# A change to a kernel

A Trainium2 kernel in raw Bass. Each change is traced through the code before it is run; then its result is given, and at the end why.

## The inputs

The reference program's inputs, by name, type and shape:

~~~text
L0_attn_x: float32 [1, 4096, 256]
L0_attn_ln_w: float32 [256]
L0_attn_ln_b: float32 [256]
L0_attn_W_in: float32 [256, 768]
L0_attn_conv_w: float32 [384, 3]
L0_attn_A: float32 [16, 16]
L0_attn_Bm: float32 [16, 384]
L0_attn_Cm: float32 [384, 16]
L0_attn_W_out: float32 [384, 256]
L0_ffn_sim_matrix: float32 [256, 16]
L0_ffn_gates: float32 [16]
L0_ffn_q_proj: float32 [16, 256, 128]
L0_ffn_k_proj: float32 [16, 256, 128]
L0_ffn_v_proj: float32 [16, 256, 128]
L0_ffn_o_proj: float32 [16, 128, 256]
L0_c: float32 [1, 256]
L0_wmod: float32 [256, 1536]
~~~

## The kernel

This version passes the check below. Parts that the changes do not touch are left out, as marked.

~~~python
from contextlib import ExitStack
import concourse.bass as bass
from concourse import mybir
F32 = mybir.dt.float32
F32R = mybir.dt.float32r
ALU = mybir.AluOpType
ACT = mybir.ActivationFunctionType
AX_X = mybir.AxisListType.X
def adaln_block_kernel(nc, x, ln_w, ln_b, w_in, conv_w, a_mat, a_mat_t, bm_t, cm_t, w_out,
                       sim, gates, q_proj, k_proj, v_proj, o_proj, cond, wmod, out):
    P = 128
    N, C = x.shape
    KC = C // P
    INNER = w_in.shape[1] // 2
    FI = INNER // P
    S = a_mat.shape[0]
    TAPS = conv_w.shape[1]
    E, _, H = q_proj.shape
    BT = 512
    TT = BT // P
    NB = N // BT
# ... lines 22 to 25 left out
    assert NB * S == P and NB % 2 == 0 and NB >= 4 and FI == 3 and KC == 2 and TT == 4 and E == 16
    assert H == P
    GT = BT * S // P
    SCAN = BT.bit_length() - 1
    X2_COLS = TT * C
    x2_dram = nc.dram_tensor("x2_scratch", (N, C), F32).ap()
# ... lines 32 to 37 left out
    def upto(i, p, per, k=0):
        return i * (2 * per) + (p * per + k)
    def wait(eng, sem, value):
        if not isinstance(value, int) or value > 0:
            eng.wait_ge(sem, value)
# ... lines 43 to 51 left out
        def wait(self):
            self.eng.wait_ge(self.sem, self.base + self.n)
# ... lines 54 to 64 left out
    with ExitStack() as whole:
# ... lines 66 to 75 left out
        modv = sb("modv", [P, 6, C])
# ... lines 77 to 79 left out
        ps = whole.enter_context(nc.psum_tensor("ps", [P, 8, 512], F32))
        memory = sb("memory", [P, 11 * C * TT + 768])
# ... lines 82 to 99 left out
        xt = carve([TT, C])
        hb = carve([TT, C])
        sg = carve([FI, BT])
        n2 = carve([TT, C], at=2 * X2_COLS)
        ht = carve([KC, BT], at=3 * X2_COLS)
        h2 = carve([TT, C])
        x2 = carve([TT, C])
        gy = carve([FI, BT])
        h2t = carve([KC, BT])
        wmod_at = taken[0]
        data = carve([FI, BT + TAPS - 1])
        cv = carve([FI, BT])
        wmod_ld = carve([KC, 6 * C], at=wmod_at)
# ... lines 113 to 117 left out
        w_third = carve([KC, 3, H], at=6 * X2_COLS + FI * BT)
# ... lines 119 to 136 left out
        powers = sb("powers", [P, SCAN, pad + P])
# ... lines 138 to 143 left out
        col_inv = sb("col_inv", [P, E])
        half_e = sb("half_e", [P, E])
        wout = sb("wout", [P, FI, C])
# ... lines 147 to 152 left out
        cw = sb("cw", [P, FI, TAPS])
        bmt = sb("bmt", [P, FI, S])
# ... lines 155 to 191 left out
        w_lo_ready = sem("w_lo_ready")
# ... lines 193 to 199 left out
        col_inv_ready = sem("col_inv_ready")
# ... lines 201 to 205 left out
        col_ss = sem("col_ss")
# ... lines 207 to 217 left out
        proj_evac = sem("proj_evac")
# ... lines 219 to 225 left out
        bu_ready = sem("bu_ready")
# ... lines 227 to 231 left out
        scan_add = sem("scan_add")
# ... lines 233 to 239 left out
        out_mm = sem("out_mm")
# ... lines 241 to 248 left out
        h2t_ready = sem("h2t_ready")
# ... lines 250 to 270 left out
        MOE_BANKS, QK_BANK = 4, 7
# ... lines 272 to 277 left out
        SCAN_AT = {1 + 2 * k: k for k in range(SCAN)}
# ... lines 279 to 290 left out
        with nc.Block() as block:
            @block.sync
            def _(sp):
# ... lines 294 to 309 left out
                for dst, src in params:
                    sp.dma_start(dst, src).then_inc(params_in, 16)
                sp.wait_ge(zeroed, 1)
                for g in range(NB):
                    rows = slice(S * g, S * g + S)
                    sp.dma_start(powers[rows, 0, pad + S * g:pad + S * g + S], a_mat_t).then_inc(a_in, 16)
                    sp.dma_start(powers_t[rows, 0, S * g:S * g + S], a_mat).then_inc(a_in, 16)
                def load_w(e0, e1):
                    for e in range(e0, e1):
                        if e >= W_BUFS:
                            sp.wait_ge(w_lo_ready, e - W_BUFS + 1)
                        for t, proj in enumerate((q_proj, k_proj, v_proj)):
                            sp.dma_start(w_staged[e % W_BUFS][:, :, t], proj[e].rearrange("(k p) h -> p k h", p=P)
                                         ).then_inc(w_in_sem[e % W_BUFS], 16)
# ... lines 324 to 345 left out
                load_w(0, 6)
                x_load(0, 1)
                load_w(6, 9)
# ... lines 349 to 357 stand in the diff
                        x_load(i + 1, p)
                    if ahead >= 1:
                        states_round(*following(i, p))
# ... lines 361 to 363 left out
                    if ahead == 0:
                        for g in range(NB - 1):
                            if g == 0:
                                sp.wait_ge(h2t_ready, NB)
# ... lines 368 to 388 left out
            def _(pool):
# ... lines 390 to 392 left out
                nc.gpsimd.memset(half_e[:], -0.5)
                nc.gpsimd.memset(eps[:], 1e-5)
                nc.gpsimd.memset(ones_f[:], 1.0).then_inc(pool_const, 1)
                pool.wait_ge(pool_const, 1)
                nc.gpsimd.affine_select(out=ident[:], in_=ones_f[:], compare_op=ALU.is_equal, fill=0.0, base=0,
                                        pattern=[[1, P]], channel_multiplier=-1).then_inc(pool_const, 1)
# ... lines 399 to 406 stand in the diff
                    link_a.done(nc.gpsimd.tensor_tensor(var_eps[:, n], mv[:, n, :, 1], eps[:], ALU.add))
                    link_a.wait()
                    nc.gpsimd.tensor_tensor(rs[:, n], var_eps[:, n], minus_half[:], ALU.pow).then_inc(rs_ready, 1)
                def first_norms(i, p):
                    link_a.block(i, p)
                    inv_std(i, p, 0)
                    inv_std(i, p, 1)
                def low_hidden(i, p):
                    pool.wait_ge(ht_ready, upto(i, p, 1, 1))
                    nc.gpsimd.tensor_tensor(xt_lo[1 - p], ht, xt_hi[1 - p].bitcast(F32), ALU.subtract
                                            ).then_inc(ht_lo_ready, 1)
                def second_norm(i, p):
                    link_b.block(i, p)
                    pool.wait_ge(mv2_ready, upto(i, p, 1, 1))
                    link_b.done(nc.gpsimd.tensor_tensor(var_eps[:, 2], mv[:, 2, :, 1], eps[:], ALU.add))
                    link_b.wait()
                    nc.gpsimd.tensor_tensor(rs[:, 2], var_eps[:, 2], minus_half[:], ALU.pow).then_inc(rs2_ready, 1)
                def residual(i, p):
                    pool.wait_ge(n2_ready, upto(i, p, 1, 1))
                    ga = modv[:, 2:3, :].to_broadcast([P, TT, C])
                    nc.gpsimd.tensor_tensor(hb, hb, ga, ALU.mult).then_inc(h_scaled, 1)
                    wait(pool, x2_out, upto(i, p, 16, 0))
                    wait(pool, h2_ready, upto(i, p, 1, 0))
                    pool.wait_ge(h_scaled, upto(i, p, 1, 1))
                    nc.gpsimd.tensor_tensor(x2, xt, hb, ALU.add).then_inc(r_ready, 1)
                def conv_out(i, p):
                    pool.wait_ge(csig_ready, upto(i, p, 1, 1))
                    nc.gpsimd.tensor_tensor(sg, sg, cv, ALU.mult).then_inc(u_ready, 1)
                def row_norms(i, p):
                    pool.wait_ge(sumsq_ready, upto(i, p, 1, 1))
                    wait(pool, w_ready, upto(i, p, 1, 0))
                    apart(pool)
                    link_b.done(nc.gpsimd.tensor_scalar(sumsq[:], sumsq[:], 1e-24, None, ALU.max))
                    link_b.wait()
                    nc.gpsimd.tensor_tensor(inv_norm[:], sumsq[:], minus_half[:], ALU.pow
                                            ).then_inc(inv_norm_ready, 1)
                    pool.wait_ge(h2t_ready, upto(i, p, 1, 1))
# ... lines 444 to 449 stand in the diff
                def pieces(ahead, c, a):
                    if ahead >= 2:
                        first_norms(*a)
                        low_hidden(*a)
                    second_norm(*c)
                    row_norms(*c)
# ... lines 456 to 462 stand in the diff
                slots(pool, slot)
            @block.scalar
            def _(act):
# ... lines 466 to 474 left out
                nc.scalar.copy(modv[:, 3], ps[:, X1, C:2 * C])
                nc.scalar.copy(modv[:, 2], ps[:, X1, 0:C]).then_inc(mod_copied, 1)
                def split_w(e0, e1):
                    for e in range(e0, e1):
                        act.wait_ge(w_in_sem[e % W_BUFS], 16 * 3 * (e // W_BUFS + 1))
                        nc.scalar.copy(w_hi[:, :, e], w_staged[e % W_BUFS]).then_inc(w_hi_ready, 1)
                def hidden(i, p):
                    act.wait_ge(n2_transposed, upto(i, p, 1, 1))
                    wait(act, moe_mm, upto(i, p, STEPS, -2 * STEPS))
                    for k in range(KC):
                        nc.scalar.activation(ht[:, k], ps[:, X1 + k, :], ACT.Identity,
                                             bias=lnb[:, k:k + 1], scale=lnw[:, k:k + 1])
# ... lines 487 to 493 stand in the diff
                        act.wait_ge(mod_mm, 1)
                        nc.scalar.mul(data[:, :, 0:TAPS - 1], ident[:, 0:FI * (TAPS - 1)].rearrange(
                            "p (f j) -> p f j", f=FI), 0.0)
# ... lines 497 to 511 stand in the diff
                    wait(act, bu_mm, upto(i, p, 1, 0))
                    act.wait_ge(ht_lo_ready, upto(i, p, 1, 1))
                    nc.scalar.activation(sg, cv, ACT.Sigmoid).then_inc(csig_ready, 1)
                def bu_store(i, p):
                    act.wait_ge(bu_mm, upto(i, p, 1, 1))
                    wait(act, bu_out, upto(i, p, 16, 0))
                    nc.scalar.copy(bu[:], ps[0:S, X1, :]).then_inc(bu_ready, 1)
                    act.wait_ge(bu_ready, upto(i, p, 1, 1))
                    act.dma_start(bu_dram[bass.ds(i * 2 + p, 1)].rearrange("a (g s) t -> s (a g) t", s=S),
                                  bu[:].rearrange("s (g t) -> s g t", g=NB)).then_inc(bu_out, 16)
                def row_squares(i, p):
                    act.wait_ge(h2_ready, upto(i, p, 1, 1))
                    wait(act, inv_norm_ready, upto(i, p, 1, 0))
                    wait(act, logits_mm, upto(i, p, 1, 0))
                    for t in range(TT):
                        ins = nc.scalar.activation(h2t[:, t // 2, (t % 2) * C:(t % 2 + 1) * C], h2[:, t], ACT.Square,
                                                   accum_out=sumsq[:, t:t + 1])
                    ins.then_inc(sumsq_ready, 1)
                def x_parts(i, p):
                    act.wait_ge(h2_transposed, upto(i, p, 1, 1))
                    act.wait_ge(sumsq_ready, upto(i, p, 1, 1))
                    src = ps[:, X1:X1 + 2, :]
                    nc.scalar.copy(h2t, src)
                    wait(act, moe_mm, upto(i, p, STEPS, -STEPS))
                    if not (isinstance(i, int) and 2 * i + p == NB - 1):
                        act.wait_ge(proj_mm, upto(i, p, 2 * FI, 4 * FI))
                    nc.scalar.copy(xt_hi[p], src).then_inc(h2t_ready, 1)
                def exp(i, p):
                    act.wait_ge(shifted_ready, upto(i, p, 1, 1))
                    nc.scalar.activation(shifted[:], shifted[:], ACT.Exp).then_inc(exp_ready, 1)
# ... lines 542 to 550 left out
                def last_tile(t):
                    tile, cols = NT - TT + t, slice(N - BT + t * P, N - BT + (t + 1) * P)
# ... lines 553 to 558 left out
                        ins.then_inc(k_hi_ready, 1)
                    nc.scalar.copy(qk_st[:, t % 2, 0], ps[:, QK_BANK, 0:P]).then_inc(qk_ready, 1)
                    act.wait_ge(qk_ready, tile + 1)
# ... lines 562 to 568 stand in the diff
                split_w(6, 9)
                def pieces(ahead, c, a, tile):
                    if ahead >= 2:
# ... lines 572 to 578 stand in the diff
                    if ahead >= 2:
                        conv_sigmoid(*a)
                    exp(*c)
                    if ahead >= 2:
# ... lines 583 to 593 stand in the diff
                    else:
                        act.wait_ge(q_in, 16)
                        act.wait_ge(moe_mm, (NB - 1) * STEPS)
# ... lines 597 to 612 left out
            def _(dve):
                link, more = Link(dve, dve_a, DVE_A), Link(dve, dve_b, DVE_B)
                taps = Link(dve, conv_link, TAPS - 2)
                tt, tr, ts = nc.vector.tensor_tensor, nc.vector.tensor_reduce, nc.vector.tensor_scalar
                def split_w(e0, e1):
                    for e in range(e0, e1):
                        dve.wait_ge(w_hi_ready, e + 1)
                        tt(w_lo[:, :, e], w_staged[e % W_BUFS], w_hi[:, :, e].bitcast(F32), ALU.subtract
                           ).then_inc(w_lo_ready, 1)
                def stats(src, n, chain):
                    for t in range(TT):
                        ins = nc.vector.bn_stats(bst[:, n, t], src[:, t])
# ... lines 625 to 630 left out
                def normalize(dst, src, n):
                    for t in range(TT):
                        ins = ts(dst[:, t], src[:, t], mv[:, n, t, 0:1], rs[:, n, t:t + 1], ALU.subtract, ALU.mult)
                    return ins
                def modulate(dst, src, n, first):
                    for t in range(TT):
                        ins = nc.vector.scalar_tensor_tensor(out=dst[:, t], in0=src[:, t], scalar=mv[:, n, t, 0:1],
                                                             in1=modv[:, first], op0=ALU.subtract, op1=ALU.mult)
                    return ins
                def shift(dst, n, second):
                    for t in range(TT):
                        ins = nc.vector.scalar_tensor_tensor(out=dst[:, t], in0=dst[:, t], scalar=rs[:, n, t:t + 1],
                                                             in1=modv[:, second], op0=ALU.mult, op1=ALU.add)
                    return ins
                def norm_piece(n, i, p):
# ... lines 646 to 649 left out
                    elif n == 1:
# ... lines 651 to 653 left out
                    elif n == 2:
# ... lines 655 to 657 left out
                    elif n == 3:
# ... lines 659 to 664 left out
                def conv_piece(j, i, p):
                    if j == 0:
                        taps.block(i, p)
                        dve.wait_ge(proj_evac, upto(i, p, 2 * FI, FI))
                    else:
                        taps.wait()
                    for f in range(FI):
                        ins = nc.vector.scalar_tensor_tensor(out=cv[:, f], in0=data[:, f, j:j + BT],
                                                             scalar=cw[:, f, j:j + 1], in1=cv[:, f],
                                                             op0=ALU.mult, op1=ALU.add)
                    if j < TAPS - 2:
                        taps.done(ins)
                    else:
                        ins.then_inc(conv_ready, 1)
# ... lines 679 to 683 left out
                def scan_step(k, i, p):
                    if k == 0 and isinstance(i, int) and i == 0 and p == 0:
                        dve.wait_ge(scan_in, 16)
                    dve.wait_ge(scan_mm, upto(i, p, SCAN, k + 1))
                    tt(scan_s[(k + 1) % 2][:], scan_s[k % 2][:], ps[:, X0, (k % 2) * GT:(k % 2 + 1) * GT], ALU.add
                       ).then_inc(scan_add, 1)
                def state_parts(i, p):
                    dve.wait_ge(scan_add, upto(i, p, SCAN, SCAN))
                    wait(dve, st_out, upto(i, p, 32, 0))
                    nc.vector.tensor_copy(s_parts[:, 0], scan_s[SCAN % 2][:]).then_inc(s_hi_ready, 1)
                    dve.wait_ge(s_hi_ready, upto(i, p, 1, 1))
                    tt(s_parts[:, 1], scan_s[SCAN % 2][:], s_parts[:, 0].bitcast(F32), ALU.subtract
                       ).then_inc(s_parts_ready, 1)
                def gate_times_y(i, p):
                    dve.wait_ge(y_mm, upto(i, p, 1, 1))
                    dve.wait_ge(proj_evac, upto(i, p, 2 * FI, 2 * FI))
                    tt(gy, gy, ps[:, X0:X0 + FI, :], ALU.mult).then_inc(gy_ready, 1)
                def op(ins):
                    more.done(ins)
                out_ps = ps[:, X0:X0 + 2, :].rearrange("p b (t c) -> p (b t) c", c=C)
                def x2_piece(n, i, p):
                    if n == 0:
                        more.block(i, p)
                        dve.wait_ge(out_mm, upto(i, p, 1, 1))
                        dve.wait_ge(r_ready, upto(i, p, 1, 1))
                        tt(x2, x2, out_ps, ALU.add).then_inc(x2_ready, 1)
                    elif n == 1:
# ... lines 711 to 714 left out
                    elif n == 2:
# ... lines 716 to 720 left out
                    elif n == 3:
# ... lines 722 to 731 left out
                def route_piece(n, i, p):
# ... lines 733 to 740 left out
                    elif n == 1:
# ... lines 742 to 747 left out
                    elif n == 2:
# ... lines 749 to 754 left out
                    elif n == 3:
# ... lines 756 to 759 left out
                    elif n == 4:
# ... lines 761 to 765 left out
                    elif n == 5:
# ... lines 767 to 770 left out
                    elif n == 6:
# ... lines 772 to 775 left out
                    elif n == 7:
# ... lines 777 to 782 left out
                    elif n == 8:
# ... lines 784 to 788 left out
                    elif n == 9:
# ... lines 790 to 797 left out
                def piece(n, kind, c, a, ahead):
                    if kind == "norm" and ahead >= 2:
                        norm_piece(n, *a)
                    elif kind == "conv" and ahead >= 2:
                        conv_piece(n, *a)
                    elif kind == "carry":
                        carry_in(*c)
                    elif kind == "gate":
                        gate_times_y(*c)
                    elif kind == "x2":
                        x2_piece(n, *c)
                    elif kind == "route":
# ... lines 810 to 814 left out
                def pow_copy(k):
                    dve.wait_ge(pow_mm, k)
                    nc.vector.tensor_copy(powers[:, k, pad:], ps[:, QK_BANK, 0:P])
                    nc.vector.tensor_copy(powers_t[:, k % 2], ps[:, QK_BANK, P:2 * P]).then_inc(pow_ready, 1)
# ... lines 819 to 834 left out
                ts(modv[:, 1], ps[:, X0, C:2 * C], 1.0, None, ALU.add)
                nc.vector.tensor_copy(modv[:, 0], ps[:, X0, 0:C])
                nc.vector.tensor_copy(modv[:, 5], ps[:, X2, C:2 * C])
                pre.done(ts(modv[:, 4], ps[:, X2, 0:C], 1.0, None, ALU.add))
# ... lines 839 to 841 left out
                ts(col_inv[:], ps[:, QK_BANK, 0:E], 1e-24, None, ALU.max).then_inc(col_ss, 1)
                norm_piece(2, 0, 0)
                pow_copy(1)
                norm_piece(3, 0, 0)
                pow_copy(2)
# ... lines 847 to 853 stand in the diff
                dve.wait_ge(mod_copied, 1)
                for n, g in enumerate((2, 5)):
                    ins = ts(g_tmp[:, n], modv[:, g], 0.0, 2.0, ALU.is_ge, ALU.mult)
# ... lines 857 to 865 left out
                    ins = nc.vector.scalar_tensor_tensor(out=modv[:, g], in0=modv[:, g], scalar=0.25,
                                                         in1=g_tmp[:, n], op0=ALU.max, op1=ALU.mult)
                ins.then_inc(mod_ready, 1)
# ... lines 869 to 876 stand in the diff
                third = slice(2 * S, 3 * S)
                tt(cm_parts[third, :], cm_ld[third, :], cm_parts[third, :].bitcast(F32), ALU.subtract
                   ).then_inc(parts_ready, 1)
                dve.wait_ge(mod_ready, 1)
                tt(wout[:], wout[:], modv[:, 2:3, :].to_broadcast([P, FI, C]), ALU.mult).then_inc(wout_ready, 1)
                dve.wait_ge(col_inv_ready, 1)
# ... lines 883 to 906 stand in the diff
                    for s in range(STEPS):
                        t, e = divmod(s, E)
                        dve.wait_ge(moe_mm, upto(i, p, STEPS, s + 1))
                        src, w, dst = ps[:, s % MOE_BANKS, 0:H3], w_cur[:, p, t, e:e + 1], acc[:, t % 2]
                        if e == 0:
# ... lines 912 to 916 left out
                            ts(dst, src, w, None, ALU.mult).then_inc(moe_acc, 1)
                        else:
                            dve.wait_ge(moe_acc, upto(i, p, STEPS, s))
                            nc.vector.scalar_tensor_tensor(out=dst, in0=src, scalar=w, in1=dst,
                                                           op0=ALU.mult, op1=ALU.add).then_inc(moe_acc, 1)
                        if ahead:
# ... lines 923 to 925 left out
                            if s in SCAN_AT:
                                scan_step(SCAN_AT[s], *c)
                                if SCAN_AT[s] == SCAN - 1:
# ... lines 929 to 931 left out
                        elif s >= MAX_FROM and (s - MAX_FROM) % 2 == 1 and (s - MAX_FROM) // 2 < MAX_EARLY:
# ... lines 933 to 935 left out
            def _(pe):
# ... lines 937 to 948 left out
                def next_power(k):
                    pe.wait_ge(pow_ready, k)
                    m, mt = powers[:, k - 1, pad:], powers_t[:, (k - 1) % 2]
                    nc.tensor.matmul(ps[:, QK_BANK, 0:P], mt, m, start=True, stop=True)
                    nc.tensor.matmul(ps[:, QK_BANK, P:2 * P], m, mt, start=True, stop=True).then_inc(pow_mm, 1)
                def n2_transposes(i, p):
                    pe.wait_ge(n2_ready, upto(i, p, 1, 1))
                    for k in range(KC):
                        for t in range(TT):
# ... lines 958 to 966 stand in the diff
                    for k in range(KC):
                        for n, (a, b) in enumerate(((win_hi, xt_hi), (win_hi, xt_lo), (win_lo, xt_hi))):
                            ins = nc.tensor.matmul(ps[:, X0 + (f + 2) % 3, :], a[:, k, cols], b[1 - p][:, k, :],
                                                   start=(k == 0 and n == 0), stop=(k == KC - 1 and n == 2))
                    ins.then_inc(proj_mm, 1)
                def input_term(i, p):
                    pe.wait_ge(u_ready, upto(i, p, 1, 1))
                    pe.wait_ge(proj_evac, upto(i, p, 2 * FI, 2 * FI))
                    wait(pe, h2t_ready, upto(i, p, 1, 0))
                    for f in range(FI):
                        ins = nc.tensor.matmul(ps[0:S, X1, :], bmt[:, f, :], sg[:, f, :],
                                               start=(f == 0), stop=(f == FI - 1))
                    ins.then_inc(bu_mm, 1)
                def carry_piece(i, p):
                    pe.wait_ge(w_ready, upto(i, p, 1, 0))
                    pe.wait_ge(s_parts_ready, upto(i, p, 1, 0))
                    nc.tensor.matmul(ps[0:S, X0, P:P + 1], powers[:, 0, pad + P - S:pad + P],
                                     scan_s[SCAN % 2][:, GT - 1:GT], start=True, stop=True).then_inc(carry_mm, 1)
                def scan_piece(k, i, p, first=False):
                    d = 1 << k
                    if k:
                        pe.wait_ge(scan_add, upto(i, p, SCAN, k))
                    elif first:
# ... lines 990 to 992 left out
                    src, dst = scan_s[k % 2], ps[:, X0, (k % 2) * GT:(k % 2 + 1) * GT]
                    if d < GT:
                        nc.tensor.matmul(dst[:, d:GT], pw_m(k), src[:, 0:GT - d], start=True, stop=True)
                        ins = nc.tensor.matmul(dst[:, 0:d], pw_m(k, 1), src[:, GT - d:GT], start=True, stop=True)
                    else:
                        ins = nc.tensor.matmul(dst, pw_m(k, d // GT), src[:], start=True, stop=True)
                    ins.then_inc(scan_mm, 1)
                def y_piece(i, p, ahead):
                    pe.wait_ge(st_in, upto(i, p, 48, 48))
                    pe.wait_ge(bu_ready, upto(i, p, 1, 1))
                    if ahead >= 2:
                        pe.wait_ge(ht_ready, upto(i, p, 1, 2))
                    for f in range(FI):
# ... lines 1006 to 1008 left out
                def out_piece(i, p):
                    pe.wait_ge(gy_ready, upto(i, p, 1, 1))
                    for t in range(TT):
                        dst = ps[:, X0 + t // 2, (t % 2) * C:(t % 2 + 1) * C]
                        for f in range(FI):
                            ins = nc.tensor.matmul(dst, gy[:, f, t * P:(t + 1) * P], wout[:, f, :],
                                                   start=(f == 0), stop=(f == FI - 1))
                    ins.then_inc(out_mm, 1)
                def h2_transposes(i, p):
                    pe.wait_ge(h2_ready, upto(i, p, 1, 1))
                    if not (isinstance(i, int) and 2 * i + p == NB - 1):
                        pe.wait_ge(proj_evac, upto(i, p, 2 * FI, 4 * FI))
# ... lines 1021 to 1025 left out
                def logits_piece(i, p):
                    pe.wait_ge(h2t_ready, upto(i, p, 1, 1))
# ... lines 1028 to 1045 left out
                                     start=True, stop=True).then_inc(max_mm, 1)
                pe.wait_ge(col_ss, 1)
                for k in range(1, 3):
# ... lines 1049 to 1077 stand in the diff
                    pe.wait_ge(xlo_ready, upto(i, p, 1, 1))
                    for s in range(STEPS):
                        t, e = divmod(s, E)
                        wait(pe, moe_acc, upto(i, p, STEPS, s - MOE_BANKS + 1))
                        rows = slice(t * P, (t + 1) * P)
                        for k in range(KC):
                            for n, (x_part, w_part) in enumerate(((xt_hi, w_hi), (xt_hi, w_lo), (xt_lo, w_hi))):
                                ins = nc.tensor.matmul(
                                    ps[:, s % MOE_BANKS, 0:H3], x_part[p][:, k, rows],
# ... lines 1087 to 1093 stand in the diff
                                carry_piece(*c)
                            if s in SCAN_AT:
                                scan_piece(SCAN_AT[s], *c)
# ... lines 1097 to 1104 left out
                        if ahead >= 2:
                            if s == PE_TRANSPOSE_N2:
                                n2_transposes(*a)
                            if PE_PROJECT <= s < PE_PROJECT + 2 * FI:
                                project(s - PE_PROJECT, *a)
                            if s == PE_BU:
                                input_term(*a)
# ... lines 1112 to 1121 left out
        o_hi = sb("o_hi", [P, E, C], F32R)
        o_lo = sb("o_lo", [P, E, C], F32R)
        o_stage = k_t.rearrange("p (e c) -> p e c", e=E)
        PB = 3
# ... lines 1126 to 1133 left out
        w_out_s = sb("w_out_s", [P, 2, TT, E])
        y = carve([2, C], at=2 * N + 4 * BT)
        yo = carve([2, C], at=2 * N + 4 * BT + 2 * C)
        x2b = sb("x2b", [P, TT, C])
# ... lines 1138 to 1159 left out
        y_acc = sem("y_acc")
# ... lines 1161 to 1163 left out
        tail_scaled = sem("tail_scaled")
        tail_summed = sem("tail_summed")
        tail_acc = sem("tail_acc")
        tail_joined = sem("tail_joined")
        out_done = [sem("out_done0"), sem("out_done1")]
        S_BANK, MAX_BANK, O_BANK, Y_BANK, NEG_BANK = 0, 2, 3, 5, 7
        MAX_BANKS = (MAX_BANK, NEG_BANK)
        SUM_BANK = Y_BANK
# ... lines 1172 to 1175 left out
        MAX_DONE = max(j for j in range(NT) if MAX_AT[j]) + 1
        O_FROM = 2 * NB
        LAG = 2
# ... lines 1179 to 1184 stand in the diff
        def n_act(j):
            return sum(by_act(m) for m in range(j))
        def n_dve(j):
            return j - n_act(j)
# ... lines 1189 to 1203 left out
        with nc.Block() as block:
# ... lines 1205 to 1223 left out
            def _(pool):
                def finish_tile(i, p, t):
                    pool.wait_ge(y_acc, upto(i, p, TT * E, (t + 1) * E))
# ... lines 1227 to 1232 left out
                def body(i, p, first, last):
                    for j in range(NT):
# ... lines 1235 to 1243 left out
                        if not first and j % PAIRS == LAG + 1 and j >= PAIRS:
                            finish_tile(*before(i, p), j // PAIRS - 1)
                    if not first:
                        finish_tile(*before(i, p), TT - 1)
                def finish():
                    done = 0
                    for j in range(NT):
                        if not by_act(j):
                            continue
                        t, a = j // PAIRS, n_act(j)
                        halves = [pf[:, a % PB, n * C:(n + 1) * C] for n in range(2)]
                        total = act_part[:, t % 2]
                        pool.wait_ge(tail_scaled, a + 1)
# ... lines 1257 to 1267 left out
            def _(act):
# ... lines 1269 to 1289 left out
                def body(i, p, first, last):
                    more = not last and not (isinstance(i, int) and i == NB // 2 - 1)
                    for j in range(NT):
                        if more and j == PB:
                            load_q(i + 1, p)
                        if first and j % 2 == 1 and j // 2 < NB - 2:
                            split_v(j // 2 + 2)
                        if first and j == O_FROM:
                            act.wait_ge(o_in, 16)
                        if first and O_FROM <= j < O_FROM + E // 2:
                            pair = slice(2 * (j - O_FROM), 2 * (j - O_FROM) + 2)
# ... lines 1301 to 1317 left out
                def finish():
# ... lines 1319 to 1321 left out
                    for j in range(NT):
                        if not by_act(j):
                            continue
                        t, a = j // PAIRS, n_act(j)
                        act.wait_ge(o_mm, (NB - 1) * NT + j + 1)
                        if a >= PB:
                            before_it = a - PB + 1
                            act.wait_ge(tail_summed, 2 * before_it - (before_it + len(ACT_PAIRS) - 1) // len(ACT_PAIRS))
# ... lines 1330 to 1336 stand in the diff
            def _(dve):
                def split_q(i, p):
                    dve.wait_ge(q_hi_ready, upto(i, p, 1, 1))
                    nc.vector.tensor_tensor(q_lo[:, p], q_st[:, p], q_hi[:, p].bitcast(F32), ALU.subtract
                                            ).then_inc(q_lo_ready, 1)
                def low_k(g):
                    dve.wait_ge(k_hi_ready, g + 1)
                    keys = slice(g * BT, (g + 1) * BT)
                    nc.vector.tensor_tensor(k_lo[:, keys], k_t[:, keys], k_hi[:, keys].bitcast(F32), ALU.subtract
                                            ).then_inc(k_lo_ready, 1)
                def low_v(g):
                    dve.wait_ge(v_hi_ready, g + 1)
                    keys = slice(g * TT, (g + 1) * TT)
                    nc.vector.tensor_tensor(v_lo[:, keys], v_all[:, keys], v_hi[:, keys].bitcast(F32), ALU.subtract
                                            ).then_inc(v_lo_ready, 1)
                def low_o(n):
                    dve.wait_ge(o_hi_ready, n + 1)
                    pair = slice(2 * n, 2 * n + 2)
# ... lines 1355 to 1379 left out
                def accumulate(i, p, j):
                    t, pair = divmod(j, PAIRS)
                    dve.wait_ge(o_mm, upto(i, p, NT, j + 1))
                    for n in range(2):
                        e = 2 * pair + n
                        src, w = ps[:, Y_BANK + j % 2, n * C:(n + 1) * C], w_out_s[:, p, t, e:e + 1]
                        if e == 0:
                            wait(dve, yo_ready, upto(i, p, TT, t - 1))
                            nc.vector.tensor_scalar(y[:, t % 2], src, w, None, ALU.mult).then_inc(y_acc, 1)
                        else:
                            dve.wait_ge(y_acc, upto(i, p, TT * E, t * E + e))
                            nc.vector.scalar_tensor_tensor(out=y[:, t % 2], in0=src, scalar=w, in1=y[:, t % 2],
                                                           op0=ALU.mult, op1=ALU.add).then_inc(y_acc, 1)
# ... lines 1393 to 1396 left out
                def softmax_sums(i, p):
# ... lines 1398 to 1400 left out
                    nc.vector.tensor_tensor(w_out_s[:, p], w_all[:, tiles(i, p, 0, TT), :],
                                            inv_sum[:].to_broadcast([P, TT, E]), ALU.mult).then_inc(w_out_ready, 1)
                    dve.wait_ge(w_out_ready, upto(i, p, 1, 1))
                def body(i, p, first, last):
                    for j in range(NT + LAG):
                        if first and j // 2 < NB - 1:
                            (low_v if j % 2 else low_k)(j // 2 + 1)
                        if first and O_FROM < j <= O_FROM + E // 2:
# ... lines 1409 to 1418 left out
                        if not first:
# ... lines 1420 to 1425 left out
                def finish():
# ... lines 1427 to 1430 left out
                    def join(t, chain):
                        dve.wait_ge(tail_summed, (t + 1) * ADDS)
                        dve.wait_ge(tail_acc, chain)
# ... lines 1434 to 1442 left out
                    for j in range(NT):
                        if by_act(j):
                            continue
                        t, pair = divmod(j, PAIRS)
# ... lines 1447 to 1453 stand in the diff
                                else:
                                    dve.wait_ge(yo_scaled, NT - TT + t - 1)
                                nc.vector.tensor_scalar(y[:, t % 2], src, w, None, ALU.mult).then_inc(tail_acc, 1)
                            else:
                                dve.wait_ge(tail_acc, chain)
                                nc.vector.scalar_tensor_tensor(out=y[:, t % 2], in0=src, scalar=w, in1=y[:, t % 2],
                                                               op0=ALU.mult, op1=ALU.add).then_inc(tail_acc, 1)
# ... lines 1461 to 1466 left out
            def _(pe):
# ... lines 1468 to 1480 left out
                def scores(i, p, j):
# ... lines 1482 to 1485 left out
                    keys, dst = slice(j * P, (j + 1) * P), ps[:, S_BANK + j % 2, :]
                    nc.tensor.matmul(dst, k_hi[:, keys], q_hi[:, p], start=True, stop=False)
                    nc.tensor.matmul(dst, k_hi[:, keys], q_lo[:, p], start=False, stop=False)
                    nc.tensor.matmul(dst, k_lo[:, keys], q_hi[:, p], start=False, stop=False)
                    nc.tensor.matmul(dst, ones_r[:], neg_row[:, p], start=False, stop=True).then_inc(s_mm, 1)
                def values(i, p, j):
# ... lines 1492 to 1494 left out
                    dst, buf = ps[:, O_BANK + p, :], j % PB
                    nc.tensor.matmul(dst, v_hi[:, j], p_hi[:, buf], start=(j == 0), stop=False)
                    nc.tensor.matmul(dst, v_lo[:, j], p_hi[:, buf], start=False, stop=False)
                    nc.tensor.matmul(dst, v_hi[:, j], p_lo[:, buf], start=False, stop=(j == NT - 1)).then_inc(pv_mm, 1)
                def sums(i, p):
                    pe.wait_ge(p_summed, upto(i, p, NT, NT))
                    wait(pe, y_acc, upto(i, p, TT * E, 0))
# ... lines 1502 to 1505 left out
                def project(i, p, j, tail=False):
                    t, pair = divmod(j, PAIRS)
                    if j == 0:
# ... lines 1509 to 1520 stand in the diff
                                               start=(n == 0), stop=(n == 2))
                    ins.then_inc(o_mm, 1)
                def start():
# ... lines 1524 to 1528 left out
                def body(i, p, first, last):
                    for j in range(NT + LAG):
                        if first and j % TT == 0 and j < NT:
                            pe.wait_ge(k_lo_ready, j // TT + 1)
                        if first and j % TT == LAG:
# ... lines 1534 to 1541 left out
                        if not first and j == 1:
                            sums(*before(i, p))
                        if not first and j >= LAG:
                            project(*before(i, p), j - LAG)
                        if j >= LAG:
                            values(i, p, j - LAG)
                    if first:
                        pe.wait_ge(o_lo_ready, E // 2)
                def finish():
                    sums(NB // 2 - 1, 1)
                    for j in range(NT):
                        project(NB // 2 - 1, 1, j, tail=True)
# ... lines 1554 to 1578 left out
~~~

## The check

Each version is built for the chip and then run in the instruction-level simulator with its race detector on. The run must end, and the outputs must be finite and agree with the reference within bounds. A version can fail by a data race, a semaphore race, a deadlock, NaN or inf, wrong values, a read of memory that it has not written, or a refusal by the build. The simulator fills memory that was never written with NaN and refuses most reads of bytes that still belong to an earlier tile.

## Change 1, to the kernel above

~~~diff
--- before.py
+++ after.py
@@ -349,9 +349,8 @@
                 scan_load(0, 0)
                 load_w(9, 12)
                 states_round(0, 0)
-                load_w(12, 15)
+                load_w(12, E)
                 x2_store(0, 0)
-                load_w(15, E)
                 scan_load(0, 1)
                 def slot(i, p, ahead):
                     if ahead >= 2:
@@ -399,8 +398,6 @@
                 for e in range(E):
                     ins = nc.gpsimd.memset(rank[:, :, e], float(E - e))
                 ins.then_inc(pool_const, 1)
-                pool.wait_ge(col_ss, 1)
-                nc.gpsimd.tensor_tensor(col_inv[:], col_inv[:], half_e[:], ALU.pow).then_inc(col_inv_ready, 1)
                 link_a, link_b = Link(pool, pool_a, POOL_A), Link(pool, pool_b, POOL_B)
                 def inv_std(i, p, n):
                     pool.wait_ge(mv_ready, upto(i, p, 2, n + 1))
@@ -444,6 +441,8 @@
                     nc.gpsimd.tensor_tensor(xt_lo[p], h2t, xt_hi[p].bitcast(F32), ALU.subtract
                                             ).then_inc(xlo_ready, 1)
                 first_norms(0, 0)
+                pool.wait_ge(col_ss, 1)
+                nc.gpsimd.tensor_tensor(col_inv[:], col_inv[:], half_e[:], ALU.pow).then_inc(col_inv_ready, 1)
                 pool.wait_ge(win_free, 1)
                 pool.wait_ge(mod_ready, 1)
                 residual(0, 0)
@@ -456,7 +455,12 @@
                     if ahead >= 2:
                         conv_out(*a)
                         residual(*a)
-                pieces(2, (0, 0), (0, 1))
+                first_norms(0, 1)
+                low_hidden(0, 1)
+                conv_out(0, 1)
+                second_norm(0, 0)
+                row_norms(0, 0)
+                residual(0, 1)
                 def slot(i, p, ahead):
                     if ahead:
                         pieces(ahead, following(i, p), (i + 1, p))
@@ -487,7 +491,7 @@
                         ins = nc.scalar.activation(xt_hi[1 - p][:, k], ps[:, X1 + k, :], ACT.Identity,
                                                    bias=lnb[:, k:k + 1], scale=lnw[:, k:k + 1])
                     ins.then_inc(ht_ready, 1)
-                def project_out(i, p, first=False):
+                def data_out(i, p, first=False):
                     wait(act, conv_ready, upto(i, p, 1, 0))
                     wait(act, u_ready, upto(i, p, 1, 0))
                     if first:
@@ -497,15 +501,18 @@
                     else:
                         nc.scalar.copy(data[:, :, 0:TAPS - 1], data[:, :, BT:BT + TAPS - 1]).then_inc(halo_ready, 1)
                         act.wait_ge(halo_ready, upto(i, p, 1, 0))
-                    for f in range(2 * FI):
+                    evacuate_projection(0, FI, i, p)
+                def gates_out(i, p):
+                    wait(act, out_mm, upto(i, p, 1, 0))
+                    evacuate_projection(FI, 2 * FI, i, p)
+                def evacuate_projection(f0, f1, i, p):
+                    for f in range(f0, f1):
                         act.wait_ge(proj_mm, upto(i, p, 2 * FI, f + 1))
                         src = ps[:, X0 + (f + 2) % 3, :]
                         if f < FI:
                             nc.scalar.copy(data[:, f, TAPS - 1:], src)
                             nc.scalar.mul(cv[:, f], src, cw[:, f, TAPS - 1:TAPS]).then_inc(proj_evac, 1)
                         else:
-                            if f == FI:
-                                wait(act, out_mm, upto(i, p, 1, 0))
                             nc.scalar.activation(gy[:, f - FI], src, ACT.Sigmoid).then_inc(proj_evac, 1)
                 def conv_sigmoid(i, p):
                     act.wait_ge(conv_ready, upto(i, p, 1, 1))
@@ -562,7 +569,8 @@
                     act.dma_start(qk_dram[:, 0, cols], qk_st[:, t % 2, 0]).then_inc(qk_out[t % 2], 16)
                 split_w(0, 3)
                 hidden(0, 0)
-                project_out(0, 0, first=True)
+                data_out(0, 0, first=True)
+                gates_out(0, 0)
                 conv_sigmoid(0, 0)
                 split_w(3, 6)
                 bu_store(0, 0)
@@ -572,7 +580,8 @@
                         hidden(*a)
                     tile(0)
                     if ahead >= 2:
-                        project_out(*a)
+                        data_out(*a)
+                        gates_out(*a)
                     tile(1)
                     row_squares(*c)
                     x_parts(*c)
@@ -583,11 +592,18 @@
                         bu_store(*a)
                     tile(2)
                     tile(3)
-                def more_weights(t):
-                    split_w(9 + 3 * t, min(12 + 3 * t, E))
-                    if t == 1:
-                        act.wait_ge(w_lo_ready, 15)
-                pieces(2, (0, 0), (0, 1), more_weights)
+                hidden(0, 1)
+                split_w(9, 12)
+                data_out(0, 1)
+                conv_sigmoid(0, 1)
+                split_w(12, 15)
+                gates_out(0, 1)
+                bu_store(0, 1)
+                split_w(15, E)
+                act.wait_ge(w_lo_ready, 15)
+                row_squares(0, 0)
+                x_parts(0, 0)
+                exp(0, 0)
                 def slot(i, p, ahead):
                     if ahead:
                         pieces(ahead, following(i, p), (i + 1, p), lambda t: evacuate(i, p, t))
@@ -847,7 +863,7 @@
                 dve.wait_ge(win_hi_ready, 1)
                 tt(win_lo, win, win_hi.bitcast(F32), ALU.subtract).then_inc(win_free, 1)
                 norm_piece(4, 0, 0)
-                for k in range(3, 6):
+                for k in range(3, 5):
                     pow_copy(k)
                 dve.wait_ge(ht_ready, 1)
                 tt(xt_lo[1], ht, xt_hi[1].bitcast(F32), ALU.subtract).then_inc(ht_lo_ready, 1)
@@ -869,8 +885,7 @@
                 split_w(0, 3)
                 for n in range(TAPS - 1):
                     conv_piece(n, 0, 0)
-                for k in range(6, SCAN):
-                    pow_copy(k)
+                pow_copy(5)
                 dve.wait_ge(csig_ready, 1)
                 tt(sg, sg, cv, ALU.mult).then_inc(u_ready, 1)
                 dve.wait_ge(cm_hi_ready, 1)
@@ -883,24 +898,26 @@
                 for k in range(KC):
                     ins = tt(sn[:, k], simt[:, k], col_inv[:], ALU.mult)
                 ins.then_inc(sn_ready, 1)
+                for k in range(6, SCAN):
+                    pow_copy(k)
                 for n in range(NORM_PIECES):
                     norm_piece(n, 0, 1)
-                    if n == 0:
+                    if n == 3:
                         split_w(3, 6)
                 split_w(6, 9)
                 for k in range(SCAN):
                     scan_step(k, 0, 0)
                 state_parts(0, 0)
+                for n in range(TAPS - 1):
+                    conv_piece(n, 0, 1)
                 split_w(9, 12)
                 gate_times_y(0, 0)
+                split_w(12, 15)
                 for n in range(X2_PIECES):
                     x2_piece(n, 0, 0)
-                for n in range(TAPS - 1):
-                    conv_piece(n, 0, 1)
-                split_w(12, 15)
+                split_w(15, E)
                 for n in range(ROUTE_PIECES):
                     route_piece(n, 0, 0)
-                split_w(15, E)
                 def slot(i, p, ahead):
                     c, a = following(i, p), (i + 1, p)
                     dve.wait_ge(w_ready, upto(i, p, 1, 1))
@@ -958,9 +975,12 @@
                             ins = nc.tensor.transpose(ps[:, X1 + k, t * P:(t + 1) * P],
                                                       n2[:, t, k * P:(k + 1) * P], ident[:])
                     ins.then_inc(n2_transposed, 1)
-                def project(f, i, p):
+                def project(f, i, p, early=False):
                     if f == 0:
                         pe.wait_ge(ht_lo_ready, upto(i, p, 1, 1))
+                        if early:
+                            pe.wait_ge(scan_add, upto(i, p, SCAN, 0))
+                    if f == (FI if early else 0):
                         wait(pe, x2_ready, upto(i, p, 1, 0))
                     wait(pe, proj_evac, upto(i, p, 2 * FI, f - 2))
                     cols = slice(f * P, (f + 1) * P)
@@ -1049,29 +1069,34 @@
                     next_power(k)
                 pe.wait_ge(mod_copied, 1)
                 n2_transposes(0, 0)
-                for k in range(3, 6):
+                for k in range(3, 5):
                     next_power(k)
                 pe.wait_ge(win_free, 1)
                 for f in range(2 * FI):
                     project(f, 0, 0)
+                next_power(5)
+                input_term(0, 0)
                 for k in range(6, SCAN):
                     next_power(k)
-                input_term(0, 0)
                 pe.wait_ge(bu_ready, 1)
                 n2_transposes(0, 1)
                 pe.wait_ge(pow_ready, SCAN)
                 for k in range(SCAN):
                     scan_piece(k, 0, 0, first=True)
+                for f in range(FI):
+                    project(f, 0, 1, early=True)
                 pe.wait_ge(parts_ready, 1)
                 pe.wait_ge(wout_ready, 1)
+                pe.wait_ge(proj_evac, 3 * FI)
                 y_piece(0, 0, 2)
                 out_piece(0, 0)
-                for f in range(2 * FI):
-                    project(f, 0, 1)
+                for f in range(FI, 2 * FI):
+                    project(f, 0, 1, early=True)
+                input_term(0, 1)
+                pe.wait_ge(bu_ready, 2)
                 h2_transposes(0, 0)
                 pe.wait_ge(sn_ready, 1)
                 logits_piece(0, 0)
-                input_term(0, 1)
                 pe.wait_ge(w_lo_ready, E)
                 def slot(i, p, ahead):
                     c, a = following(i, p), (i + 1, p)
@@ -1087,7 +1112,7 @@
                                     w_part[:, k, e].rearrange("p t h -> p (t h)"),
                                     start=(k == 0 and n == 0), stop=(k == KC - 1 and n == 2))
                         ins.then_inc(moe_mm, 1)
-                        if e == 3 and t:
+                        if e == 4 and t:
                             qk_transposes(i, p, t - 1)
                         if ahead:
                             if s == 0:
@@ -1179,6 +1204,7 @@
         PAIRS = E // 2
         assert TT * PAIRS == NT and TT * KG == NT
         ACT_PAIRS = (1, 3, 5)
+        TAIL_BANKS = (5, 6, 0, 1, 2, 7)
         act_part = p_sum[:, 0].rearrange("p (a c) -> p a c", a=2)
         def by_act(j):
             return j % PAIRS in ACT_PAIRS
@@ -1330,7 +1356,8 @@
                         for n in range(2):
                             e = 2 * (j % PAIRS) + n
                             ins = nc.scalar.mul(pf[:, a % PB, n * C:(n + 1) * C],
-                                                ps[:, Y_BANK + j % 2, n * C:(n + 1) * C], w_out_s[:, 1, t, e:e + 1])
+                                                ps[:, TAIL_BANKS[j % len(TAIL_BANKS)], n * C:(n + 1) * C],
+                                                w_out_s[:, 1, t, e:e + 1])
                         ins.then_inc(tail_scaled, 1)
                 cycle(act, start, body, finish)
             @block.vector
@@ -1447,7 +1474,8 @@
                         dve.wait_ge(o_mm, (NB - 1) * NT + j + 1)
                         for n in range(2):
                             e = 2 * pair + n
-                            src, w = ps[:, Y_BANK + j % 2, n * C:(n + 1) * C], w_out_s[:, 1, t, e:e + 1]
+                            src = ps[:, TAIL_BANKS[j % len(TAIL_BANKS)], n * C:(n + 1) * C]
+                            w = w_out_s[:, 1, t, e:e + 1]
                             if e == 0:
                                 if t < 2:
                                     dve.wait_ge(yo_ready, NT - TT)
@@ -1509,12 +1537,16 @@
                         pe.wait_ge(ot_lo_ready, upto(i, p, 1, 1))
                         pe.wait_ge(inv_sum_ready, upto(i, p, 1, 1))
                     if tail:
-                        if j >= 2:
-                            wait(pe, tail_acc, 2 * n_dve(j - 1))
-                            wait(pe, tail_scaled, n_act(j - 1))
+                        held = j - len(TAIL_BANKS) + 1
+                        if held > 0:
+                            wait(pe, tail_acc, 2 * n_dve(held))
+                            wait(pe, tail_scaled, n_act(held))
+                        elif j < 2:
+                            pe.wait_ge(y_acc, (NB - 1) * TT * E)
                     else:
                         wait(pe, y_acc, upto(i, p, TT * E, 2 * (j - 1)))
-                    rows, dst = slice(t * P, (t + 1) * P), ps[:, Y_BANK + j % 2, :]
+                    rows = slice(t * P, (t + 1) * P)
+                    dst = ps[:, TAIL_BANKS[j % len(TAIL_BANKS)] if tail else Y_BANK + j % 2, :]
                     for n, (a, b) in enumerate(((ot_hi, o_hi), (ot_hi, o_lo), (ot_lo, o_hi))):
                         ins = nc.tensor.matmul(dst, a[:, p, rows],
                                                b[:, 2 * pair:2 * pair + 2].rearrange("p e c -> p (e c)"),
~~~

### Trace

1. Hunks in order, without judgement.
   - SP: `load_w(12, E)` now comes before `x2_store(0, 0)`. This touches the `w_staged` buffers, `w_in_sem` and `w_lo_ready`.
   - Pool: the `col_inv` power moves behind `first_norms(0, 0)`. `pieces(2, (0, 0), (0, 1))` is unrolled with `conv_out(0, 1)` early and `residual(0, 1)` last.
   - ACT: `project_out` splits into `data_out` (f 0 to 2) and `gates_out` (f 3 to 5). The prologue pieces are unrolled, and `bu_store(0, 1)` now stands before `row_squares(0, 0)` and `x_parts(0, 0)`.
   - DVE: power copies 5 and 6 to 8 move, `split_w(3, 6)` moves to norm piece 3, and `conv_piece(n, 0, 1)` moves before `gate_times_y(0, 0)`.
   - PE: `project` gains `early`. `next_power(5)` moves behind the first projection. `project(f, 0, 1)` is split around `y_piece`. `input_term(0, 1)` and a wait for `bu_ready` 2 move ahead of `h2_transposes(0, 0)`.
   - Slot: `e == 3` becomes `e == 4` for `qk_transposes`.
   - Tail: `TAIL_BANKS = (5, 6, 0, 1, 2, 7)` replaces two banks for the last projections, with new waits.

2. Weight loads. `W_BUFS` is set in lines left out; `w_third` suggests 3. With 3, loads 6 to 8 wait for `w_lo_ready` 4 to 6, which DVE's `split_w(3, 6)` gives after norm piece 3 of (0, 1). Does that piece need something behind those loads? `x_load(0, 1)` is issued before `load_w(6, 9)`, and `rs_ready` comes from `first_norms(0, 1)` on Pool. No printed line makes a cycle. Loads 12 to 14 need `w_lo_ready` 10 to 12 from `split_w(9, 12)`, and load 15 needs 13 from `split_w(12, 15)`. Neither split waits for `x2_store`.

3. `w_third` sits at `6 * X2_COLS + FI * BT`, the address of `h2t`, which `row_squares` overwrites. If it is buffer 2, its last expert is 14. `act.wait_ge(w_lo_ready, 15)` still precedes `row_squares(0, 0)`, so that overlay is closed.

4. Pool's `col_inv`. `first_norms(0, 0)` needs `mv_ready` 1 and 2. DVE waits for `col_inv_ready` only after norm piece 4, `mod_ready` and `wout_ready`, so the moved power runs in time. `half_e` was filled before the wait for `pool_const` 1.

5. Powers. SCAN is 9. `next_power(5)` needs `pow_ready` 5, and DVE supplies copies up to 4 before it. `pow_copy(5)` precedes `u_ready`, and PE issues `next_power(5)` before `input_term(0, 0)`. Copies 6 to 8 come after `u_ready` on DVE and after `input_term(0, 0)` on PE. The two queues agree.

6. Early projection. f = 0, 1, 2 of (0, 1) write banks X0+2, X0 and X0+1. The scan uses X0, and `pe.wait_ge(scan_add, upto(i, p, SCAN, 0))` asks for 9, the end of the first scan. `ht_lo_ready` 2 comes after `hidden(0, 1)` has read X1 and X1+1. `y_piece` then overwrites X0 to X0+2 behind `pe.wait_ge(proj_evac, 3 * FI)`, that is 6 + 3 = 9, which `data_out(0, 1)` reaches. No bank conflict remains there.

7. Gates. f = 3 waits for `x2_ready` 1, given after DVE has added `out_ps`. `gates_out(0, 1)` waits for `out_mm` 1 before it rewrites `gy`. `conv_piece(0, 0, 1)` waits for `proj_evac` 9, available before the gate; `conv_ready` then reaches 2, `csig_ready` 2 and, through Pool's early `conv_out(0, 1)`, `u_ready` 2. The chain up to `input_term(0, 1)` on PE is fed.

8. `input_term(0, 1)` has three waits: `pe.wait_ge(u_ready, upto(i, p, 1, 1))` for 2, `proj_evac` for 6 + 6 = 12, and `wait(pe, h2t_ready, upto(i, p, 1, 0))`. Is the third one empty in the prologue? `upto` returns `i * (2 * per) + (p * per + k)`. With i = 0, p = 1, per = 1, k = 0 that is 1. The helper `wait` skips only ints that are not positive, so PE really executes a wait for `h2t_ready` >= 1. For (0, 0) the value was 0, so the wait vanished there.

9. Who raises `h2t_ready` to 1? The printed increment is in `x_parts`: `nc.scalar.copy(xt_hi[p], src).then_inc(h2t_ready, 1)`. Its first call is `x_parts(0, 0)`, and its first line is `act.wait_ge(h2_transposed, upto(i, p, 1, 1))`, for 1. That count belongs to `h2_transposes(0, 0)` on PE; the incrementing line falls in the part left out. On the new PE queue `h2_transposes(0, 0)` stands after `input_term(0, 1)` and after `pe.wait_ge(bu_ready, 2)`.

10. Could another increment satisfy it? Consumers use `upto(i, p, 1, 1)` as the count of `x_parts` calls (Pool's `row_norms` waits for 1 on (0, 0), `logits_piece` likewise), so an extra earlier increment would release those readers before `h2t` exists. The old order, with `input_term(0, 1)` after `logits_piece(0, 0)`, met the wait trivially. Each engine has one instruction stream, and the Trainium skill's architecture page has engines synchronise only through semaphores, so PE cannot pass its own wait.

11. The ring is closed a second way. On ACT `bu_store(0, 1)` precedes `x_parts(0, 0)` and waits `act.wait_ge(bu_mm, upto(i, p, 1, 1))`, that is 2. `bu_mm` 2 is the increment at the end of the blocked `input_term(0, 1)`. So PE waits on ACT's `x_parts`, while ACT is parked on PE's `bu_mm`. Every schedule reaches this, since step 7 shows nothing else stops PE earlier.

12. Remaining places, briefly. The tail bank wait is `held = j - 5`; j = 6 waits for tile 0's accumulation or scaling, which used the same bank 5, so reuse of the six banks matches. j = 0 and 1 wait for `y_acc`, j = 2 to 5 use banks 0, 1, 2 and 7, and they follow that wait on the same queue. The last readers of those four banks are partly in lines left out. The `e == 4` shift cannot be judged fully without `qk_transposes`.

13. Weighing. The storage overlays and projection banks in printed lines are closed, and the tail is never reached. Certain on every schedule is the wait of step 8: `input_term(0, 1)` needs `h2t_ready` 1, which needs `h2_transposes(0, 0)` queued behind it on PE. The forecast is a deadlock in the prologue.

Verdict before the run: it deadlocks (chance of passing: 3 in 100).

### Result

The version deadlocked.

~~~text
DeadlockException: Deadlock detected!
simulate(): machine quiescent with 18 timeline(s) still parked — deadlock:
  Core 0: ACT waits for PE, PE waits for ACT.
  The program has branches, so an instruction said to be still to come may never run.
  Core 0: ACT is stuck at I-985 (EventSemaphore, just before kernel.py:525): bu_mm (Sem144) is 1 and must be >= 2. PE I-6051 (Matmult, kernel.py:997) would add 1, but comes 2 instructions after I-6049, where PE is stuck; 4 more instructions would add to it.
  Core 0: PE is stuck at I-6049 (Matmult, kernel.py:997): h2t_ready (Sem168) is 0 and must be >= 1. ACT I-1001 (TensorCopy, kernel.py:545) would add 1, but comes 11 instructions after I-985, where ACT is stuck; 5 more instructions would add to it.
  Core 0: DVE is stuck at I-2136 (TensorTensor, kernel.py:636): w_hi_ready (Sem110) is 15 and must be >= 16. ACT I-990 (TensorCopy, kernel.py:484) would add 1, but comes 3 instructions after I-985, where ACT is stuck.
  Core 0: PL is stuck at I-558 (EventSemaphore, just before kernel.py:436): sumsq_ready (Sem165) is 0 and must be >= 1. ACT I-996 (Activation, kernel.py:534) would add 1, but comes 8 instructions after I-985, where ACT is stuck; 5 more instructions 
~~~

## Trying a fix

Steps 8, 9 and 11 found it: PE I-6049 has `h2t_ready` 0 of 1, ACT I-985 has `bu_mm` 1 of 2. That wait protects X1 from an earlier `x_parts`; here none precedes `input_term(0, 1)`, so only this call should omit it. `bu_ready` 2 protects the following transposes.

~~~diff
--- before.py
+++ after.py
@@ -990,8 +990,9 @@
                                                    start=(k == 0 and n == 0), stop=(k == KC - 1 and n == 2))
                     ins.then_inc(proj_mm, 1)
-                def input_term(i, p):
+                def input_term(i, p, early=False):
                     pe.wait_ge(u_ready, upto(i, p, 1, 1))
                     pe.wait_ge(proj_evac, upto(i, p, 2 * FI, 2 * FI))
-                    wait(pe, h2t_ready, upto(i, p, 1, 0))
+                    if not early:
+                        wait(pe, h2t_ready, upto(i, p, 1, 0))
                     for f in range(FI):
                         ins = nc.tensor.matmul(ps[0:S, X1, :], bmt[:, f, :], sg[:, f, :],
@@ -1093,5 +1094,5 @@
                 for f in range(FI, 2 * FI):
                     project(f, 0, 1, early=True)
-                input_term(0, 1)
+                input_term(0, 1, early=True)
                 pe.wait_ge(bu_ready, 2)
                 h2_transposes(0, 0)
~~~

PE can raise `bu_mm` to 2 before `h2_transposes(0, 0)`, so `bu_store(0, 1)` and then `x_parts(0, 0)` run. The wait for `proj_evac` 12 still protects X1 from the projections, and `u_ready` 2 follows `hidden(0, 1)`. Slots keep their `h2t_ready` wait. The remaining risk is a second fault in parts never reached: the left-out readers around `e == 4`, or the tail banks. The printed waits there look consistent, so a pass is likely. Chance of passing: 84 in 100.

The patched version passed the check.

The run confirms that the prologue now ends and that the race detector accepts the order without this wait; no chip run was made. The patch cures the fault and gives up no printed part of the change. The forecast's remark that `proj_evac` 12 protects X1 assumes, from left-out lines, that X1 is among the projection banks. The `e == 4` shift and the tail banks passed together with the rest and are not proven singly.

## Why change 1 failed

The rule is that a cycle of in-order waits lets none of its members proceed; it comes from the code and the message. Before the change, `input_term(0, 1)` followed `logits_piece(0, 0)`, which already waits for `h2t_ready` 1, so the wait was met on arrival.

A chip would hang too: the Trainium skill's page on debugging hangs lists unsatisfiable semaphore waits as a cause (not run).

The trace in hindsight. The forecast of a deadlock was right. Step 8 decided it by evaluating the wait, and steps 9 and 11 supplied the PE and ACT sides. Steps 2 and 3 rested on a guessed `W_BUFS`, and step 9 placed the `h2_transposed` increment in left-out lines. The result shows 15 copies of `split_w` done, so the loads up to expert 14 had arrived, and PE got through the early projection of steps 6 and 7. The deadlocked run never reached the tail banks and the `e == 4` shift of step 12; the patched version keeps both and passed.

To carry over. When a call is moved ahead of another on one engine's queue, recompute each semaphore wait inside it for its arguments and check that no increment it needs depends on something now queued behind it.
